# A change to a kernel

A Trainium2 kernel in raw Bass. Each change is traced through the code before it is run; then its result is given, and at the end why.

## The inputs

From the reference program:

~~~python
kernel_name = 'mk_xattn_ffn_d4_seqx_r8_65de11'
~~~

The reference program's inputs, by name, type and shape:

~~~text
x: float32 [2, 256, 512]
ctx_4096: float32 [2, 512, 512]
mask_1x1xSxS2_ff0: float32 [1, 1, 256, 512]
L0_xattn_x1_scale: float32 [1]
L0_xattn_x1_zp: float32 [1]
L0_xattn_x2_scale: float32 [1]
L0_xattn_x2_zp: float32 [1]
L0_ffn_qweight: int32 [8, 512, 16]
L0_ffn_lut4: float32 [512, 16]
L0_ffn_lut8: float32 [512, 256]
L0_ffn_bias: float32 [512]
L1_xattn_Wq_d: float32 [512, 64]
L1_xattn_W_qk: float32 [64, 512]
L1_xattn_Wkv_d: float32 [512, 32]
L1_xattn_Wv_u: float32 [32, 512]
L1_ffn_w_gate: float32 [1376, 512]
L1_ffn_w_up: float32 [1376, 512]
L1_ffn_w_down: float32 [512, 1376]
L1_ffn_s_gate: float32 [1]
L1_ffn_s_up: float32 [1]
L1_ffn_s_down: float32 [1]
L2_xattn_q_proj_w: float32 [4096, 512]
L2_xattn_k_proj_w: float32 [1024, 512]
L2_xattn_v_proj_w: float32 [1024, 512]
L2_xattn_o_proj_w: float32 [512, 4096]
L2_xattn_q_norm_w: float32 [128]
L2_xattn_k_norm_w: float32 [128]
L2_ffn_router_weight: float32 [64, 512]
L2_ffn_router_bias: float32 [64]
L2_ffn_expert_bias: float32 [64, 512]
L3_xattn_conv_w: float32 [1, 2, 7]
L3_xattn_bn_gamma: float32 [1]
L3_xattn_bn_beta: float32 [1]
L3_ffn_Wb: float32 [512, 512]
L3_ffn_bias: float32 [512]
L3_ffn_Wr: float32 [8, 512]
L3_ffn_A: float32 [8, 16, 512]
L3_ffn_Bm: float32 [8, 512, 16]
~~~

## The kernel

This version passes the check below. Parts that the changes do not touch are left out, as marked.

~~~python
from contextlib import ExitStack
import numpy as np
import concourse.bass as bass
from concourse import mybir
F32, BF16, I32, U16, F32R = mybir.dt.float32, mybir.dt.bfloat16, mybir.dt.int32, mybir.dt.uint16, mybir.dt.float32r
ALU = mybir.AluOpType
ACT = mybir.ActivationFunctionType
AX = mybir.AxisListType
P = 128
B, SEQ, D = 2, 256, 512
CTX = 512
TILES = B * SEQ // P
TPB = SEQ // P
KT = D // P
CTILES = B * CTX // P
# ... lines 16 to 19 left out
class Own:
    def __init__(self, engine, semaphore):
        self.engine, self.semaphore, self.count = engine, semaphore, 0
    def __call__(self, instruction):
        instruction.then_inc(self.semaphore, 1)
        self.count += 1
    def wait(self):
        self.engine.wait_ge(self.semaphore, self.count)
class Core:
    def __init__(self, nc, stack):
        self.nc, self.stack, self.norms, self.turned, self.label = nc, stack, 0, 0, ""
        self.used, self.stale = [], []
        sb = self.sbuf
        self.x = sb("x", [P, TILES, D], F32)
        self.xn = sb("xn", [P, TILES, D], F32)
        self.xnT = sb("xnT", [P, KT, TILES * P], F32)
        self.ctxT = sb("ctxT", [P, KT, B * CTX], F32)
        self.ident = sb("ident", [P, P], F32)
        self.ident16 = sb("ident16", [P, P], BF16)
        self.ones = sb("ones", [P, P], F32)
        self.minus_half = sb("minus_half", [P, 8], F32)
        self.stats = sb("stats", [P, TILES, 6], F32)
        self.meanvar = sb("meanvar", [P, TILES, 2], F32)
        self.varep = sb("varep", [P, TILES], F32)
        self.rstd = sb("rstd", [P, TILES], F32)
        bisection_buffers(self)
        self.bank = [stack.enter_context(nc.psum_tensor(f"bank{i}", [P, 512], F32)) for i in range(BANKS)]
        self.vown = Own(nc.vector, self.keep("vector_own"))
        self.pown = Own(nc.gpsimd, self.keep("gpsimd_own"))
        self.aown = Own(nc.scalar, self.keep("scalar_own"))
        self.variance_ready = self.keep("variance_ready")
        self.rstd_ready = self.keep("rstd_ready")
        self.xn_ready = self.keep("xn_ready")
        self.xnT_in_psum = self.keep("xnT_in_psum")
        self.down_psum = self.keep("down_psum")
        self.last_updated = self.keep("last_updated")
        self.down_scale = self.sbuf("down_scale", [P, TILES], F32)
        self.xnT_ready = self.keep("xnT_ready")
        self.x_loaded = self.keep("x_loaded")
        self.tile_variance = self.keep("tile_variance")
        self.tile_rstd = self.keep("tile_rstd")
        self.tile_xn = self.keep("tile_xn")
        self.tile_norms = 0
        self.ctxT_loaded = self.keep("ctxT_loaded")
    def sbuf(self, name, shape, dtype, stack=None, side="left"):
        return (stack or self.stack).enter_context(self.nc.sbuf_tensor(self.label + name, shape, dtype, side=side))
# ... lines 66 to 68 left out
    def begin(self, layer):
        self.label = layer.__name__ + "_"
# ... lines 71 to 74 left out
    def keep(self, name):
        return self.stack.enter_context(self.nc.semaphore(name))
def at(step, per, c):
    i, offset = step
    return per * offset + c if i is None else i * (2 * per) + (per * offset + c)
def after(step, steps=1):
    return step[0], step[1] + steps
def is_start(step):
    return step[0] is None and step[1] == 0
class LoopOwn:
    def __init__(self, engine, semaphore, i, per, base):
        self.engine, self.semaphore, self.i, self.per, self.base, self.count = engine, semaphore, i, per, base, 0
    def __call__(self, instruction):
        instruction.then_inc(self.semaphore, 1)
        self.count += 1
# ... lines 90 to 95 stand in the diff
    def __call__(self, instruction):
        instruction.then_inc(self.semaphore, 1)
        self.count += 1
    def wait(self):
        self.engine.wait_ge(self.semaphore, at(self.step, self.per, self.count))
# ... lines 101 to 103 left out
def norm_statistics(k):
    v = k.nc.vector
    for t in range(TILES):
        k.vown(v.bn_stats(k.stats[:, t, :], k.x[:, t, :]))
    k.vown.wait()
    for t in range(TILES):
        k.vown(v.bn_aggr(k.meanvar[:, t, :], k.stats[:, t, :]))
    k.vown.wait()
    v.tensor_scalar(k.varep[:, :], k.meanvar[:, :, 1], EPS, None, ALU.add).then_inc(k.variance_ready, 1)
def norm_rows(k, n, halves=None):
    v = k.nc.vector
    v.wait_ge(k.rstd_ready, n + 1)
    for t in range(TILES):
        to, source = k.xn[:, t, :], k.x[:, t, :]
        if halves is not None:
# ... lines 119 to 140 left out
def tile_norms_vector(k, n, ready=None):
    v, own = k.nc.vector, k.vown
    done = {}
    def stats(t):
        if ready is not None:
# ... lines 146 to 148 left out
    def aggregate(t):
        v.wait_ge(own.semaphore, done["s", t])
        own(v.bn_aggr(k.meanvar[:, t, :], k.stats[:, t, :]))
        done["a", t] = own.count
    def variance(t):
        v.wait_ge(own.semaphore, done["a", t])
        v.tensor_scalar(k.varep[:, t:t + 1], k.meanvar[:, t, 1:2], EPS, None, ALU.add).then_inc(k.tile_variance, 1)
    def rows(t):
# ... lines 157 to 176 left out
    v, own = k.nc.vector, k.vown
# ... lines 178 to 199 left out
class TernaryWeights:
    PIECES = [(GATE, f, P, INNER) for f in range(KT)] + [(UP, f, P, INNER) for f in range(KT)] + \
# ... lines 202 to 204 left out
    def __init__(self, k, stack, dram, scratch):
        sb = lambda name, shape, dtype: k.sbuf("tw_" + name, shape, dtype, stack)
        small = lambda name, shape, dtype: k.sbuf("tw_" + name, shape, dtype)
        self.dram, self.scratch = dram, scratch
        self.total = small("total", [P, len(self.PIECES)], F32)
        self.sums = small("sums", [P, 3], F32)
        self.bound = small("bound", [P, 2, 3], F32)
        self.winv = small("winv", [P, 3], F32)
        self.wscale = small("wscale", [P, 3], F32)
        self.scales = small("scales", [P, 3], F32)
        self.raw = sb("raw", [P, 2, PIECE], F32)
        self.rounded = sb("rounded", [P, 2, PIECE], BF16)
        names = ("scales_loaded", "zeroed", "summed", "total_psum", "totals_taken", "bounds_ready", "rounded_ready")
        self.scales_loaded, self.zeroed, self.summed, self.total_psum, self.totals_taken, self.bounds_ready, \
            self.rounded_ready = (k.keep("tw_" + x) for x in names)
        self.loaded = [k.keep(f"tw_loaded{p}") for p in range(2)]
        self.stored = [k.keep(f"tw_stored{p}") for p in range(2)]
# ... lines 222 to 225 left out
def ternary_load(k, i, loads_before):
    tw, sp = k.ternary, k.nc.sync
    w, f, rows, width = tw.PIECES[i]
# ... lines 229 to 245 left out
def ternary_sums_scalar(k, i):
    tw, a = k.ternary, k.nc.scalar
    _, _, rows, width = tw.PIECES[i]
# ... lines 249 to 252 left out
    a.activation(raw, raw, ACT.Abs, accum_out=tw.total[0:rows, i:i + 1]).then_inc(tw.summed, 1)
def ternary_sums_vector(k, i):
    tw, v = k.ternary, k.nc.vector
    _, _, rows, width = tw.PIECES[i]
# ... lines 257 to 264 left out
def ternary_bounds_vector(k, bank):
# ... lines 266 to 269 left out
        last = k.vown(v.tensor_reduce(tw.sums[:, w:w + 1], bank[:, tw.FIRST_OF[w]:tw.FIRST_OF[w + 1]], AX.X, ALU.add))
    k.vown.wait()
    v.engine_nop().then_inc(tw.totals_taken, 1)
    k.vown(v.tensor_scalar(tw.sums[:, :], tw.sums[:, :], 1.0 / (INNER * D), None, ALU.mult))
    k.vown.wait()
    k.vown(v.tensor_scalar(tw.bound[:, 0, :], tw.sums[:, :], EPS, None, ALU.add))
    k.vown(v.tensor_tensor(tw.wscale[:, :], tw.sums[:, :], tw.scales[:, :], ALU.mult))
    k.vown.wait()
    k.vown(v.reciprocal(tw.winv[:, :], tw.bound[:, 0, :]))
    k.vown(v.tensor_scalar(tw.bound[:, 1, :], tw.bound[:, 0, :], -1.0, None, ALU.mult))
    k.vown.wait()
# ... lines 281 to 284 left out
    for i, (w, f, rows, width) in enumerate(tw.PIECES):
# ... lines 286 to 296 left out
def ternary_round_sync(k):
    tw, sp = k.ternary, k.nc.sync
    count = len(tw.PIECES)
    def store(i):
        w, f, rows, width = tw.PIECES[i]
# ... lines 302 to 306 left out
        sp.dma_start(ternary_of(tw.scratch[w], w, f, rows, width, 3 * P), source).then_inc(tw.stored[n % 2], 16)
    sp.wait_ge(tw.summed, count)
# ... lines 309 to 317 left out
def layer0(k, dram):
# ... lines 319 to 323 left out
    PLANES, BITS = 4, 32
# ... lines 325 to 328 left out
    CODES = 2 ** PLANES
    OT = D // P
    with ExitStack() as s:
# ... lines 332 to 360 left out
        S_ = {x: k.sem(f"l0_{x}") for x in names}
# ... lines 362 to 364 left out
        with nc.Block(no_gpsimd_drain=True) as block:
            @block.sync
            def _(sp):
# ... lines 368 to 375 left out
                sp.dma_start(k.ctxT[:, :, :], dram["ctxT"].rearrange("(f p) r -> p f r", p=P)).then_inc(k.ctxT_loaded, 16)
# ... lines 377 to 379 left out
            def _(g):
# ... lines 381 to 414 left out
            def _(v):
# ... lines 416 to 419 left out
                def choose(o):
                    v.wait_ge(S_["leaves_ready"], o + 1)
                    if o in BY_POOL:
                        v.wait_ge(S_["leaves_pool"], list(BY_POOL).index(o) + 1)
                    left = tree[:, o % BUFFERS, :, :]
                    for level in range(1, PLANES):
                        step = 2 ** (level - 1)
                        count = CODES // 2 // (2 * step)
# ... lines 428 to 495 left out
            def _(a):
# ... lines 497 to 569 left out
            def _(pe):
# ... lines 571 to 668 left out
class ContextParts:
    def __init__(self, k, stack):
        self.parts = k.sbuf("context_parts", [P, 2, KT, B * CTX], F32R, stack, side="right")
        self.high, self.low = k.keep("context_high"), k.keep("context_low")
def context_split(k):
    c, g = k.context, k.nc.gpsimd
    for f in range(KT):
        g.tensor_copy(c.parts[:, 0, f, :], k.ctxT[:, f, :]).then_inc(c.high, 1)
        g.wait_ge(c.high, f + 1)
        g.tensor_tensor(c.parts[:, 1, f, :], k.ctxT[:, f, :], c.parts[:, 0, f, :], ALU.subtract).then_inc(c.low, 1)
class LatentWeights:
    def __init__(self, k, stack):
        sb = lambda name, shape, dtype: k.sbuf("l1_" + name, shape, dtype, stack)
        self.wq = sb("wq", [P, KT, 2 * LQ], F32)
        self.wkv = sb("wkv", [P, KT, P], F32)
        self.raw_v = sb("raw_v", [P, D], F32)
        self.raw_qk = sb("raw_qk", [P, HEADS1 * P], F32)
        self.wqk = sb("wqk", [P, 2, HEADS1 * P], F32R)
        self.wv = sb("wv", [P, D], F32R)
        self.keysT = sb("keysT", [P, B, CTX], F32R)
        self.qk_loaded, self.ctx_loaded, self.wq_loaded, self.wqk_high, self.wqk_low, self.wv_high, self.keys_psum, \
            self.keys_high = (k.keep("l1w_" + x) for x in ("qk_loaded", "ctx_loaded", "wq_loaded", "wqk_high", "wqk_low",
                                                           "wv_high", "keys_psum", "keys_high"))
# ... lines 692 to 703 left out
def layer1_attention(k, dram):
# ... lines 705 to 708 left out
    HEADS, HD = HEADS1, D // HEADS1
    SCALE = LKV ** -0.5
    QUADS = HEADS // 4
    UNITS = TILES * HEADS
# ... lines 713 to 718 left out
    with ExitStack() as s:
# ... lines 720 to 730 left out
        k.flags = k.xn[:, 3, :].bitcast(BF16).rearrange("p (j c) -> p j c", j=2)
# ... lines 732 to 735 left out
        S_ = {x: k.sem(f"l1a_{x}") for x in names}
        S, T, O, Q, X = k.bank[0:3], k.bank[3:5], k.bank[5], k.bank[6], k.bank[7]
        first = k.bank[0:2]
# ... lines 739 to 747 left out
        with nc.Block(no_gpsimd_drain=True) as block:
            @block.sync
            def _(sp):
# ... lines 751 to 753 left out
            def _(g):
# ... lines 755 to 760 left out
            def _(pe):
# ... lines 762 to 830 left out
                for b in range(B):
                    pe.wait_ge(k.xnT_ready, TILES * m + TPB * (b + 1))
                    rows = slice(b * SEQ, (b + 1) * SEQ)
# ... lines 834 to 865 left out
            def _(v):
# ... lines 867 to 920 left out
                counts = 0
# ... lines 922 to 965 left out
            def _(a):
# ... lines 967 to 971 left out
                def exponentials(u):
# ... lines 973 to 975 left out
                    a.activation(probs[:, u % 4, :], S[u % 3][:, :], ACT.Exp, bias=negmax[:, tile(u), head(u):head(u) + 1],
                                 accum_out=sums[:, tile(u), head(u):head(u) + 1]).then_inc(S_["probs_ready"], 1)
# ... lines 978 to 1012 left out
def layer1_ffn(k, dram):
# ... lines 1014 to 1020 left out
    with ExitStack() as s:
# ... lines 1022 to 1046 left out
        half = lambda h: slice(h * TPB, (h + 1) * TPB)
        G, U, T, O = k.bank[0:2], k.bank[2:4], k.bank[4:6], k.bank[6:8]
        with nc.Block(no_gpsimd_drain=True) as block:
            @block.sync
            def _(sp):
# ... lines 1052 to 1061 left out
            def _(g):
# ... lines 1063 to 1068 left out
            def _(a):
# ... lines 1070 to 1073 left out
                for t in range(TILES):
                    a.wait_ge(k.tile_xn, TILES * n + t + 1)
                    a.activation(t1[:, t, :], k.xn[:, t, :], ACT.Abs, accum_out=beta[:, t:t + 1]).then_inc(beta_ready, 1)
                x4T_copy(0)
                x4T_copy(1)
                def x8T_copy(t):
                    for half, (first, last) in enumerate(((0, 8), (8, IT))):
                        a.wait_ge(x8T_psum, 2 * t + half + 1)
                        rows = P if half == 0 else TAIL
# ... lines 1083 to 1108 left out
            def _(v):
# ... lines 1110 to 1190 left out
            def _(pe):
# ... lines 1192 to 1201 left out
                def turn8(t):
                    pe.wait_ge(x8_ready, t + 1)
                    for f in range(IT):
                        rows = P if f < IT - 1 else TAIL
                        half = f // 8
                        if f % 8 == 0 and t >= 1:
                            pe.wait_ge(x8T_ready, 2 * (t - 1) + half + 1)
# ... lines 1209 to 1226 left out
                def down(t):
# ... lines 1228 to 1231 left out
                    for f in range(IT):
                        rows = P if f < IT - 1 else TAIL
# ... lines 1234 to 1261 left out
class GroupWeights:
    def __init__(self, k, stack, dram):
        sb = lambda name, shape, dtype: k.sbuf("l2_" + name, shape, dtype, stack)
        self.sp = k.nc.sync
        self.ctxT2 = k.context.parts
        self.wq = sb("wq2", [P, 2, KT, GW2], F32R)
        self.wkv = sb("wkv2", [P, 2, KT, 2 * HD2], F32R)
        self.raw_kv = sb("raw_kv", [P, KT, 2 * HD2], F32)
        self.raw_q = sb("raw_qo", [P, KT, GW2], F32)
        self.wq_dram = dram["wqT"].rearrange("(f p) (g c) -> g p f c", p=P, c=GW2)
        self.wkv_dram = dram["wkvT"].rearrange("(f p) (g c) -> g p f c", p=P, c=2 * HD2)
        self.kv_loaded, self.q_loaded, self.kv_high, self.q_high, self.kv_low, self.q_low = (k.keep("l2w_" + x) for x in (
            "kv_loaded", "q_loaded", "kv_high", "q_high", "kv_low", "q_low"))
# ... lines 1275 to 1284 left out
        last = g.tensor_tensor(gw.wkv[:, 1, f:f + 2], gw.raw_kv[:, f:f + 2, :], gw.wkv[:, 0, f:f + 2], ALU.subtract)
# ... lines 1286 to 1290 left out
        last = g.tensor_tensor(gw.wq[:, 1, f], gw.raw_q[:, f, :], gw.wq[:, 0, f], ALU.subtract)
# ... lines 1292 to 1300 left out
def layer2_attention(k, dram):
    nc, n, gw = k.nc, k.tile_norms - 1, k.group_weights
    HEADS, GROUPS, HD, REP, GW = 32, GROUPS2, HD2, REP2, GW2
    STEPS = GROUPS * B
    UNITS = REP * TPB
    PAIRS = REP
    CHUNKS = 1 + TPB
    KV = CPB // 2
    COPIES = KV + TPB
# ... lines 1310 to 1320 stand in the diff
        wo = k.sbuf("wo2", [P, 2, REP, D], F32R, s)
        raw_o = gw.raw_q
        rows = k.xn
        k.flags = k.xn[:, 3, :].bitcast(BF16).rearrange("p (j c) -> p j c", j=2)
        masked = k.xnT[:, 0:2, :]
# ... lines 1326 to 1332 left out
        values = k.sbuf("values2", [P, 2, CTILES, HD], F32R, s)
# ... lines 1334 to 1337 left out
        probsT = k.sbuf("probsT2", [P, 2, 2, CPB, SEQ], F32R, s)
        statistics = k.stats[:, :, :].rearrange("p t s -> p (t s)")
        negmax, sums, inverse = (statistics[:, j * UNITS:(j + 1) * UNITS] for j in range(3))
        names = ("mask_loaded", "o_loaded", "o_high", "o_low", "xnT_psum", "xnT_high", "xnT_low",
                 "keyscale_ready", "stepped", "kv_psum", "q_psum", "rows_copied",
# ... lines 1343 to 1349 stand in the diff
        batch = lambda step: step[1] % B
        def group(step):
            i, offset = step
            return offset // 2 if i is None else i + offset // 2
        def kv_bank(step, j):
            return (S if is_start(step) else J)[j]
        def chunk_rows(step, c):
            return probs[:, 2, :] if is_start(step) and c == KEYS else rows[:, c, :]
        def added(step, c):
            return at(after(step), TPB, c)
        def headed(step, c):
            return at(after(step), 2, c)
        def turned(step, c):
            b, source = batch(step), R[:, :]
            if c == KEYS:
# ... lines 1365 to 1370 stand in the diff
                def load_o(group):
                    sp.dma_start(raw_o[:, :, :], wo_dram[group]).then_inc(S_["o_loaded"], 16)
                def spread_inverse(step):
                    sp.wait_ge(S_["inverse_ready"], at(step, 1, 1))
                    sp.dma_start(k.inverse_dram[:, :], inverse).then_inc(S_["inverse_stored"], 16)
                    sp.wait_ge(S_["inverse_stored"], at(step, 16, 16))
                    sp.dma_start(spread, k.inverse_dram.rearrange("q u -> (q u)").unsqueeze(0)
                                 .broadcast_to([P, P * UNITS])).then_inc(S_["spread_loaded"], 16)
                def run(step, last=False):
                    if step[1] % 2 == 1:
                        if not last:
                            sp.wait_ge(gw.kv_low, group(step) + 2)
                            gw.load_kv(group(step) + 2)
                        sp.wait_ge(gw.q_low, group(step) + 2)
                        load_o(group(step))
                        if not last:
                            sp.wait_ge(S_["o_low"], 2 * group(step) + 2)
                            gw.load_q(group(step) + 2)
                    spread_inverse(step)
# ... lines 1390 to 1397 left out
                run((None, 0))
                with sp.Fori(0, STEPS // 2 - 1) as i:
                    run((i, 1))
                    run((i, 2))
                run((None, STEPS - 1), last=True)
# ... lines 1403 to 1406 left out
            def _(g):
# ... lines 1408 to 1414 left out
                def o_weights_low(step, half):
                    heads = slice(half * REP // 2, (half + 1) * REP // 2)
                    if half == 0:
# ... lines 1418 to 1420 left out
                def norm(step, own, c):
                    g.wait_ge(S_["rows_copied"], at(step, COPIES, KV if c == KEYS else KV + c + 1))
                    g.sem_inc(S_["stepped"], 1)
# ... lines 1424 to 1430 left out
                def scale_heads(step, j):
                    heads = slice(2 * j, 2 * j + 2)
# ... lines 1433 to 1436 left out
                    factors = spread.rearrange("p (q u) -> p u q", u=UNITS)[:, 2 * TPB * j:2 * TPB * (j + 1), :]
                    g.tensor_tensor(now, now, factors, ALU.mult).then_inc(S_["mix_scaled"], 1)
                    g.wait_ge(S_["out_added"], added(after(step, -1), TPB))
                    g.wait_ge(S_["mix_scaled"], at(step, 2, j + 1))
                    g.sem_inc(S_["stepped"], 1)
                    g.tensor_copy(headsT[:, 0, heads, :], mixed[:, heads, :]).then_inc(S_["heads_high"], 1)
# ... lines 1443 to 1459 stand in the diff
                        return
# ... lines 1461 to 1467 stand in the diff
                g.sem_inc(S_["heads_low"], 2)
                own = StepOwn(g, S_["gpsimd_steps"], start, 2 * CHUNKS)
                tile_norm_gpsimd(k, n, 2)
# ... lines 1471 to 1481 stand in the diff
            @block.tensor
            def _(pe):
                def product(out, stationary, moving, half=None):
                    count = len(stationary)
                    tiles = range(count) if half is None else range(count)[half * count // 2:(half + 1) * count // 2]
                    for f in tiles:
                        for x, (a, b) in enumerate(PARTS):
                            last = pe.matmul(out, stationary[f][a], moving[f][b], start=f == 0 and x == 0,
                                             stop=f == count - 1 and x == 2)
                    return last
                def project_kv(step, j, h):
                    if j == 0 and h == 0:
                        pe.wait_ge(gw.kv_low, group(step) + 1)
                    if h == 0 and step[0] is None and step[1] == 1:
                        pe.wait_ge(S_["rows_copied"], KV + j + 1)
                    elif h == 0:
                        pe.wait_ge(S_["rows_copied"], at(after(step, -1), COPIES, KV + j + 1))
                        pe.wait_ge(S_["out_added"], added(after(step, -3), j + 1))
# ... lines 1500 to 1505 left out
                def project_q(step, t, half):
                    if half == 0 and t == 0:
                        pe.wait_ge(gw.q_low, group(step) + 1)
                    if half == 0 and not is_start(step):
                        pe.wait_ge(S_["values_low"], at(step, KV, t + 1))
                    token = (batch(step) * TPB + t) * P
                    if half == 0 and is_start(step):
                        pe.wait_ge(k.last_updated, t + 1)
                        pe.wait_ge(S_["xnT_low"], t + 1)
                    last = product(J[t][:, :],
                                   [[xnT2[:, a, f, token:token + P] for a in range(2)] for f in range(KT)],
                                   [[wq[:, b, f, :] for b in range(2)] for f in range(KT)], half)
                    if half == 1:
                        last.then_inc(S_["q_psum"], 1)
                def project_out(step, t, half, drained=None):
                    if t == 0:
                        pe.wait_ge(S_["o_low"], 2 * group(step) + half + 1)
                        pe.wait_ge(S_["heads_low"], headed(step, half + 1))
                    if half == 0 and drained is not None:
                        pe.wait_ge(S_["rows_copied"], at(drained, COPIES, KV + t + 1))
                    elif half == 0:
                        pe.wait_ge(S_["out_added"], added(after(step, -1), t + 1))
                    token = t * P
                    last = product(J[t][:, :],
                                   [[headsT[:, a, h, token:token + P] for a in range(2)] for h in range(REP)],
                                   [[wo[:, x, h, :] for x in range(2)] for h in range(REP)], half)
                    if half == 1:
                        last.then_inc(S_["out_psum"], 1)
# ... lines 1534 to 1541 left out
                def scores(step, u):
                    h, q = u // TPB, u % TPB
                    if not is_start(step) or u >= 2:
                        pe.wait_ge(S_["max_ready"], at(step, UNITS, u - 1))
# ... lines 1546 to 1553 left out
                def turn_probs(step, u):
                    if not is_start(step) or u >= 2:
                        pe.wait_ge(S_["probsT_low"], at(step, UNITS, u - 1))
                    pe.wait_ge(S_["exp_ready"], at(step, UNITS, u + 1))
# ... lines 1558 to 1561 left out
                def mix(step, p):
                    if not is_start(step) or p >= 1:
                        pe.wait_ge(S_["mix_copied"], at(step, PAIRS, p))
                    pe.wait_ge(S_["probsT_low"], at(step, UNITS, 2 * p + 2))
# ... lines 1566 to 1569 left out
                def fill(step, u, first, last):
                    following, before = after(step), after(step, -1)
# ... lines 1572 to 1586 left out
                    if not first:
                        drained = None if last else following
                        if u == 5:
                            project_out(before, 0, 0, drained)
                        if u == 6:
                            project_out(before, 0, 1, drained)
                        if u == 7:
                            project_out(before, 1, 0, drained)
                            project_out(before, 1, 1, drained)
                def run(step, first=False, last=False):
                    following, before = after(step), after(step, -1)
                    for u in range(UNITS):
                        fill(step, u, first, last)
                        turn_probs(step, u)
                        if u + 2 < UNITS:
                            scores(step, u + 2)
                        elif not last:
                            scores(following, u + 2 - UNITS)
                        if u == 0 and not first:
                            mix(before, PAIRS - 1)
                        if u == 2:
                            mix(step, 0)
                        if u == 5:
                            mix(step, 1)
                        if u == 6:
                            mix(step, 2)
                        if not last and u in (4, 5, 6):
                            turn_rows(following, TURNS[u - 4])
                start, final = (None, 0), (None, STEPS - 1)
# ... lines 1616 to 1622 left out
                pe.sem_inc(S_["kv_psum"], 1)
# ... lines 1624 to 1649 left out
            def _(a):
                def sum_squares(c, h, source):
                    return a.activation(squares[:, h, :], source, ACT.Square,
                                        accum_out=ssq[:, c, h:h + 1])
# ... lines 1654 to 1675 left out
                def rowsT_high(step, c):
                    a.wait_ge(S_["rowsT_psum"], at(step, CHUNKS, TURNS.index(c) + 1))
# ... lines 1678 to 1682 left out
                def exponentials(step, u):
                    a.wait_ge(S_["max_ready"], at(step, UNITS, u + 1))
                    if u >= 3:
                        a.wait_ge(S_["probsT_psum"], at(step, UNITS, u - 2))
                    elif not is_start(step):
                        a.wait_ge(S_["probsT_psum"], at(step, UNITS, min(u - 1, 0)))
                    a.activation(probs[:, u % 3, :], masked[:, u % 2, :], ACT.Exp, bias=negmax[:, u:u + 1],
                                 scale=-1.0, accum_out=sums[:, u:u + 1]).then_inc(S_["exp_ready"], 1)
                def probsT_high(step, u):
                    p = u // 2
                    a.wait_ge(S_["probsT_psum"], at(step, UNITS, u + 1))
# ... lines 1694 to 1697 left out
                def copy_mixed(step, p):
                    a.wait_ge(S_["mix_psum"], at(step, PAIRS, p + 1))
                    a.wait_ge(S_["heads_low"], headed(after(step, -1), p // 2 + 1))
# ... lines 1701 to 1714 left out
                def run(step, first=False, last=False):
                    following, before = after(step), after(step, -1)
                    odd = step[1] % 2 == 1
                    for u in range(UNITS):
                        if u == 1 and not first:
                            copy_mixed(before, PAIRS - 1)
                        if not last:
                            if u in (2, 3):
                                copy_kv(following, u - 2)
                            if u == 4:
                                copy_q(following, 0)
                            if u in (5, 6, 7):
                                rowsT_high(following, TURNS[u - 5])
                            if u == 5:
                                copy_q(following, 1)
                        if u in (3, 6, 7):
                            copy_mixed(step, (3, 6, 7).index(u))
                        if u + 1 < UNITS:
                            exponentials(step, u + 1)
                        elif not last:
                            exponentials(following, 0)
                        probsT_high(step, u)
                        if odd and u == 1:
                            o_weights_high(step)
                        if not odd and u == 4:
                            kv_weights_high(group(step) + 1)
                        if not odd and u in (5, 6):
                            q_weights_high(group(step) + 1, u - 5)
                start, final = (None, 0), (None, STEPS - 1)
# ... lines 1744 to 1760 left out
                run(start, first=True)
                with a.Fori(0, STEPS // 2 - 1) as i:
                    run((i, 1))
                    run((i, 2))
                run(final, last=True)
                copy_mixed(final, PAIRS - 1)
            @block.vector
            def _(v):
# ... lines 1769 to 1773 left out
                def rowsT_low(step, c):
                    v.wait_ge(S_["rowsT_high"], at(step, CHUNKS, TURNS.index(c) + 1))
# ... lines 1776 to 1781 left out
                def maximum(step, u):
                    v.wait_ge(S_["scores_psum"], at(step, UNITS, u + 1))
                    if not is_start(step) or u >= 2:
                        v.wait_ge(S_["exp_ready"], at(step, UNITS, u - 1))
                    v.sem_inc(S_["stepped"], 1)
                    v.tensor_tensor_reduce(masked[:, u % 2, :], S[u % 2][:, :], mask[:, u % TPB, :], -1.0, 3.4e38,
                                           ALU.add, ALU.min, negmax[:, u:u + 1]).then_inc(S_["max_ready"], 1)
                def invert(step):
                    v.wait_ge(S_["exp_ready"], at(step, UNITS, UNITS))
                    v.wait_ge(S_["heads_low"], headed(after(step, -1), 2))
                    v.reciprocal(inverse, sums).then_inc(S_["inverse_ready"], 1)
                def probsT_low(step, u):
                    p = u // 2
                    v.wait_ge(S_["probsT_high"], at(step, UNITS, u + 1))
                    columns = slice(u % 2 * P, (u % 2 + 1) * P)
                    v.tensor_tensor(probsT[:, 1, p % 2, :, columns], T[u % 2][:, :].rearrange("p (c q) -> p c q", c=CPB),
                                    probsT[:, 0, p % 2, :, columns], ALU.subtract).then_inc(S_["probsT_low"], 1)
                def add_out(step, t):
                    v.wait_ge(S_["out_psum"], at(step, TPB, t + 1))
                    tile = batch(step) * TPB + t
# ... lines 1802 to 1816 stand in the diff
                            rowsT_low(following, TURNS[u - 5])
                        if u + 1 < UNITS:
                            maximum(step, u + 1)
                        elif not last:
                            maximum(following, 0)
                        if not last:
                            if u in (2, 3):
                                values_low(following, u - 2)
                            if u == 5:
# ... lines 1826 to 1842 stand in the diff
                    v.tensor_tensor(xnT2[:, 1, :, t * P:(t + 1) * P], T[t % 2][:, :].rearrange("p (f c) -> p f c", f=KT),
                                    xnT2[:, 0, :, t * P:(t + 1) * P], ALU.subtract).then_inc(S_["xnT_low"], 1)
                def last_update(t):
                    v.wait_ge(k.down_psum, t + 1)
                    v.scalar_tensor_tensor(k.x[:, t, :], J[t - TPB][:, :], k.down_scale[:, t:t + 1], k.x[:, t, :],
# ... lines 1848 to 1851 left out
                turned_low(0)
                last_update(3)
                turned_low(1)
                tile_rows_vector(k, n, 2)
                tile_variance_vector(k, 3)
# ... lines 1857 to 1891 stand in the diff
    k.found = k.sbuf("found", [P, CTILES], I32)
# ... lines 1893 to 1898 stand in the diff
def row_tile(ctxT, r):
    return ctxT[:, r // B, r % B * CTX:(r % B + 1) * CTX]
def bisection_start_count(k, own, j):
    own.wait()
    for r in (2 * j, 2 * j + 1):
        own(k.nc.vector.tensor_scalar(k.flags[:, r % 2], row_tile(k.ctxT, r), 0.0, 0.0, ALU.is_ge, ALU.add,
                                      accum_out=k.counts[:, r:r + 1]))
def bisection_start_update(k, own):
    v = k.nc.vector
    bit, mask = k.bits[:, 0, :], k.bits[:, 1, :]
    own(v.memset(k.set_bit[:, :], -1))
    own(v.memset(bit, 2 ** 30))
    own.wait()
    own(v.tensor_scalar(k.flip[:, :], k.counts[:, :], float(TOPK), None, ALU.is_lt))
    own(v.tensor_scalar(k.candidate[:, :], k.set_bit[:, :], 1, None, ALU.logical_shift_right))
    own.wait()
    own(v.tensor_scalar(mask, k.flip[:, :], -1.0, None, ALU.mult))
    own.wait()
    own(v.tensor_scalar(k.found[:, :], mask, 31, None, ALU.logical_shift_left))
    own(v.tensor_tensor(mask, mask, k.candidate[:, :], ALU.bitwise_xor))
# ... lines 1919 to 1921 left out
    own(v.tensor_tensor(k.candidate[:, :], k.found[:, :], mask, ALU.bitwise_or))
FRONT_COUNTS = 2
def first_flags(k):
    return k.xnT[:, 0, :].bitcast(BF16).rearrange("p (j c) -> p j c", j=2)
def bisection_count(k, own, j, flags=None):
    own.wait()
# ... lines 1928 to 1941 stand in the diff
    own.wait()
    if piece == 0:
        for j in two:
            own(v.tensor_scalar(k.flags[:, j], row[j], limit[:, r + j:r + j + 1], 0.0, ALU.is_gt, ALU.add,
                                accum_out=k.above[:, r + j:r + j + 1]))
    if piece == 1:
        for j in two:
            own(v.tensor_scalar(row[j][:, SEQ:2 * SEQ], row[j][:, 0:SEQ], limit[:, r + j:r + j + 1], None, ALU.is_equal))
        own(v.tensor_scalar(k.left[:, r:r + 2], k.above[:, r:r + 2], -1.0, float(TOPK), ALU.mult, ALU.add))
    if piece == 2:
        for j in two:
            own(v.tensor_tensor_scan(row[j][:, 0:SEQ], row[j][:, SEQ:2 * SEQ], row[j][:, SEQ:2 * SEQ], 0.0, ALU.add, ALU.max))
    if piece == 3:
        for j in two:
            own(v.scalar_tensor_tensor(row[j][:, SEQ:2 * SEQ], row[j][:, 0:SEQ], k.left[:, r + j:r + j + 1],
                                       row[j][:, SEQ:2 * SEQ], ALU.is_le, ALU.mult))
    if piece == 4:
        for j in two:
# ... lines 1960 to 1965 stand in the diff
    own.wait()
    own(v.scalar_tensor_tensor(k.enough[:, :], k.counts[:, :], float(TOPK), k.flip[:, :], ALU.is_ge, ALU.not_equal))
    own.wait()
    own(v.tensor_tensor(k.set_bit[:, :], k.enough[:, :], bit, ALU.mult))
    own.wait()
    own(v.tensor_tensor(k.found[:, :], k.found[:, :], k.set_bit[:, :], ALU.bitwise_or))
    own(v.tensor_scalar(k.bits[:, :, :], k.bits[:, :, :], 1, None, ALU.logical_shift_right))
    own.wait()
    own(v.tensor_tensor(k.candidate[:, :], k.found[:, :], lower, ALU.bitwise_or))
TAPS = 7
HALF = TAPS // 2
def tail(k, dram):
# ... lines 1978 to 1985 left out
    with ExitStack() as s:
# ... lines 1987 to 2031 left out
        S_ = {x: k.sem(f"tail_{x}") for x in names}
# ... lines 2033 to 2036 left out
        with nc.Block(no_gpsimd_drain=True) as block:
            @block.sync
            def _(sp):
# ... lines 2040 to 2057 left out
            def _(g):
# ... lines 2059 to 2069 left out
            def _(pe):
# ... lines 2071 to 2111 left out
                for j, (blk, c) in enumerate((blk, c) for blk in (1, 0, 2) for c in range(2)):
                    first, end = max(0, 1 - blk), min(KT, KT + 1 - blk)
# ... lines 2114 to 2157 left out
                for t in range(TILES):
                    pe.matmul(last_bank(t)[:, :], lowT[:, t * P:(t + 1) * P], bm[:, :],
                              start=False, stop=True, skip_group_check=True).then_inc(S_["out_psum"], 1)
            @block.vector
            def _(v):
# ... lines 2163 to 2311 left out
                for t in range(TILES):
                    v.wait_ge(S_["out_psum"], t + 1)
                    v.tensor_tensor(k.x[:, t, :], last_bank(t)[:, :], k.x[:, t, :], ALU.add).then_inc(S_["x_done"], 1)
            @block.scalar
            def _(a):
# ... lines 2317 to 2336 left out
                for b in range(B):
                    for branch in range(BRANCHES):
                        a.wait_ge(S_["parts_ready"], 2 * b + branch + 1)
                        for f in range(KT):
                            last = a.activation(gated[:, branch, f, b, :], parts[:, branch, f, b, :], ACT.Copy,
                                                accum_out=features[:, 1, f, branch, b:b + 1])
# ... lines 2343 to 2359 left out
def build(nc, dram, out):
# ... lines 2361 to 2363 left out
    with ExitStack() as stack:
        k = Core(nc, stack)
        k.inverse_dram = inverse
        def run(*layers):
            for layer in layers:
                k.begin(layer)
                layer(k, dram)
# ... lines 2371 to 2412 left out
        for row in range(P):
# ... lines 2414 to 2422 left out
def kernel(**inputs):
# ... lines 2424 to 2429 left out
    for name, a in layout({n: _np.asarray(v) for n, v in inputs.items()}).items():
        arrays[f"in_{name}"] = a
        dram[name] = nc.dram_tensor(f"in_{name}", a.shape, _mybir.dt.from_np(a.dtype), kind="ExternalInput").ap()
# ... lines 2433 to 2435 left out
~~~

## The check

Each version is built for the chip and then run in the instruction-level simulator with its race detector on. The run must end, and the outputs must be finite and agree with the reference within bounds. A version can fail by a data race, a semaphore race, a deadlock, NaN or inf, wrong values, a read of memory that it has not written, or a refusal by the build. The simulator fills memory that was never written with NaN and refuses most reads of bytes that still belong to an earlier tile. The race detector takes semaphore waits and drains, with what follows from them, as order. Queue order serves between TensorE's matmuls and transposes, except in the row-tile case below; on another engine it does not order a compute instruction's write after an earlier compute instruction's read, whatever the distance. It also counts as data races, when nothing orders them, two engines on one PSUM bank and 32-partition quadrant, reads included; two matmuls from different row tiles of one tiling mode into one bank and quadrant; and two Pool instructions in which different Q7 cores both read or both write the same 16 partitions, the cores being counted from each operand's start partition. A wait on an engine's compute instruction covers its earlier compute instructions. Most reads of SBUF or PSUM bytes last written under another tensor's name are refused, padding included.

## Change 1, to the kernel above

~~~diff
--- before.py
+++ after.py
@@ -90,6 +90,15 @@
     def wait(self):
         value = self.base + self.count
         self.engine.wait_ge(self.semaphore, value if self.i is None else self.i * self.per + value)
+class Steps:
+    def __init__(self, engine, semaphore, step, per, first):
+        self.engine, self.semaphore, self.step, self.per, self.count = engine, semaphore, step, per, first
+    def __call__(self, instruction):
+        instruction.then_inc(self.semaphore, 1)
+        self.count += 1
+    def wait(self, but=0):
+        if self.step[0] is not None or self.count > but:
+            self.engine.wait_ge(self.semaphore, at(self.step, self.per, self.count - but))
 class StepOwn:
     def __init__(self, engine, semaphore, step, per):
         self.engine, self.semaphore, self.step, self.per, self.count = engine, semaphore, step, per, 0
@@ -1310,11 +1319,13 @@
     SCALE = HD ** -0.5
     KEYS = TPB
     TURNS = (KEYS, 0, 1)
-    CHOICE = {STEPS - 2: (0,), STEPS - 1: (2, 4, 6)}
-    OWN_START, OWN_STEP = BISECT_PER_ROUND - 2 * FRONT_COUNTS, 2 * BISECT_PER_ROUND
-    OWN_AT = {x: OWN_START + OWN_STEP * x for x in (0, 1, 2, STEPS - 3, STEPS - 2)}
-    OWN_AT[STEPS - 1] = OWN_AT[STEPS - 2] + BISECT_PER_ROUND + CHOICE_COUNT
-    OWN_END = OWN_AT[STEPS - 1] + 3 * CHOICE_COUNT
+    COUNTS_AT = (0, 3, 5, 8, 10, 13, 15, 18, 20)
+    HALF_ROUNDS = COUNTS_AT[-1] // HALF_ROWS
+    SEARCHED = 2 * (BITS - 2)
+    WHOLE, REST = divmod(SEARCHED, HALF_ROUNDS)
+    LOOPS = (WHOLE - 1) // 2
+    CHOICE = {STEPS - 4 + j: 2 * j for j in range(4)}
+    CHOICE_AT = (0, 1, 2, 3, 5)
     with ExitStack() as s:
         ctxT2, wq, wkv = gw.ctxT2, gw.wq, gw.wkv
         xnT2 = k.sbuf("xnT2", [P, 2, KT, TILES * P], F32R, s)
@@ -1343,7 +1354,7 @@
                  "gpsimd_steps", "rows_normed", "rowsT_psum", "rowsT_high", "rowsT_low", "values_high",
                  "values_low", "scores_psum", "max_ready", "exp_ready", "inverse_ready", "inverse_stored", "spread_loaded",
                  "probsT_psum", "probsT_high", "probsT_low", "mix_psum", "mix_copied", "mix_scaled", "heads_high",
-                 "heads_low", "out_psum", "out_added", "bisection")
+                 "heads_low", "out_psum", "out_added", "rows_counted", "search_updated", "choice")
         S_ = {x: k.sem(f"l2a_{x}") for x in names}
         S, T, V, R, J = k.bank[0:2], k.bank[2:4], k.bank[4], k.bank[5], k.bank[6:8]
         wo_dram = dram["woT"].rearrange("(g h p) c -> g p h c", p=P, h=REP)
@@ -1365,6 +1376,13 @@
                 return [keysT[:, part, b * CTX:(b + 1) * CTX] for part in range(2)], source
             return ([queriesT[:, part, :, c * P:(c + 1) * P] for part in range(2)],
                     source.rearrange("p (h q) -> p h q", h=REP))
+        def half_rounds(step):
+            i, offset = step
+            return HALF_ROUNDS if i is not None or offset < WHOLE else REST if offset == WHOLE else 0
+        def search_steps(j):
+            return BEGIN_STEPS + UPDATES * (2 + j)
+        def half_of(step, j):
+            return (HALF_ROUNDS * step[1] + j) % 2
         with nc.Block(no_gpsimd_drain=True) as block:
             @block.sync
             def _(sp):
@@ -1443,17 +1461,26 @@
                     g.wait_ge(S_["heads_high"], at(step, 2, j + 1))
                     g.tensor_tensor(headsT[:, 1, heads, :], mixed[:, heads, :], headsT[:, 0, heads, :], ALU.subtract)\
                      .then_inc(S_["heads_low"], 1)
+                def updates(step, j):
+                    return Steps(g, S_["search_updated"], step, UPDATES * HALF_ROUNDS, search_steps(j))
+                def update_half(step, j):
+                    if j < half_rounds(step):
+                        g.wait_ge(S_["rows_counted"], at(step, COUNTS_AT[-1], HALF_ROWS * (2 + j)))
+                        search_update(k, updates(step, j), half_of(step, j), step[1] == WHOLE and j >= REST - 2, S_["stepped"])
                 def run(step, first=False, last=False):
                     following, before = after(step), after(step, -1)
                     odd = step[1] % 2 == 1
                     own = StepOwn(g, S_["gpsimd_steps"], following, 2 * CHUNKS)
                     if not first:
+                        update_half(before, 4)
                         scale_heads(before, 0)
                         scale_heads(before, 1)
+                    update_half(step, 0)
                     if odd:
                         o_weights_low(step, 0)
                     if not last:
                         norm(following, own, KEYS)
+                    update_half(step, 1)
                     if odd:
                         o_weights_low(step, 1)
                     if last:
@@ -1461,7 +1488,9 @@
                     norm(following, own, 0)
                     if not odd:
                         kv_weights_low(step)
+                    update_half(step, 2)
                     norm(following, own, 1)
+                    update_half(step, 3)
                     if not odd:
                         q_weights_low(step)
                 start = (None, 0)
@@ -1471,11 +1500,17 @@
                 norm(start, own, KEYS)
                 tile_norm_gpsimd(k, n, 3)
                 norm(start, own, 0)
+                search_begin(k, Steps(g, S_["search_updated"], start, UPDATES * HALF_ROUNDS, 0))
+                search_update(k, updates(start, -2), 0, False, S_["stepped"])
                 norm(start, own, 1)
+                g.wait_ge(S_["rows_counted"], HALF_ROWS)
+                search_update(k, updates(start, -1), 1, False, S_["stepped"])
                 run(start, first=True)
-                with g.Fori(0, STEPS // 2 - 1) as i:
+                with g.Fori(0, LOOPS) as i:
                     run((i, 1))
                     run((i, 2))
+                for x in range(2 * LOOPS + 1, STEPS - 1):
+                    run((None, x))
                 run((None, STEPS - 1), last=True)
                 for j in range(2):
                     scale_heads((None, STEPS - 1), j)
@@ -1802,15 +1837,11 @@
                     v.tensor_tensor(k.x[:, tile, :], J[t][:, :], k.x[:, tile, :], ALU.add).then_inc(S_["out_added"], 1)
                 def run(step, first=False, last=False):
                     following, before = after(step), after(step, -1)
-                    own = LoopOwn(v, S_["bisection"], step[0], 2 * OWN_STEP, OWN_AT[step[1]])
-                    pairs = CHOICE.get(step[1], ())
-                    pieces = [(r, piece) for r in pairs for piece in range(CHOICE_PIECES)]
-                    chosen_from = 4 if step[1] == STEPS - 2 else 0 if pairs else UNITS
+                    rows = HALF_ROWS * half_rounds(step)
+                    own = Steps(v, S_["rows_counted"], step, COUNTS_AT[-1], HALF_ROWS)
                     for u in range(UNITS):
                         if u:
                             probsT_low(step, u - 1)
-                        elif not first:
-                            probsT_low(before, UNITS - 1)
                         if u == UNITS - 1:
                             invert(step)
                         if not last and u in (6, 7):
@@ -1826,17 +1857,16 @@
                                 rowsT_low(following, KEYS)
                         if not first and u == 7:
                             add_out(before, 0)
-                        if u < chosen_from:
-                            bisection_count(k, own, u % 4)
-                            if u % 4 == 3:
-                                bisection_update(k, own)
-                        else:
-                            units = UNITS - chosen_from
-                            at_u = [(x - chosen_from) * len(pieces) // units for x in (u, u + 1)]
-                            for r, piece in pieces[at_u[0]:at_u[1]]:
-                                choose_piece(k, own, r, piece)
+                        for x in range(*(min(c, rows) for c in COUNTS_AT[u:u + 2])):
+                            j, row = divmod(x, HALF_ROWS)
+                            if row == 0:
+                                v.wait_ge(S_["search_updated"], at(step, UPDATES * HALF_ROUNDS, search_steps(j - 1)))
+                            row_count(k, own, HALF_ROWS * half_of(step, j) + row)
+                        if step[1] in CHOICE and u in CHOICE_AT:
+                            choose_piece(k, choosing, CHOICE[step[1]], CHOICE_AT.index(u))
                     if not first:
                         add_out(before, 1)
+                    probsT_low(step, UNITS - 1)
                 start, final = (None, 0), (None, STEPS - 1)
                 def turned_low(t):
                     v.wait_ge(S_["xnT_high"], t + 1)
@@ -1857,35 +1887,37 @@
                 v.wait_ge(S_["mask_loaded"], 48)
                 v.scalar_tensor_tensor(keyscale[:, 0:1], weights[:, 0:1], SCALE, weights[:, 1:2], ALU.mult, ALU.mult)\
                  .then_inc(S_["keyscale_ready"], 1)
-                own = LoopOwn(v, S_["bisection"], None, 2 * OWN_STEP, 0)
+                own, choosing = Steps(v, S_["rows_counted"], start, COUNTS_AT[-1], 0), Own(v, S_["choice"])
                 values_low(start, 0)
                 values_low(start, 1)
                 tile_rows_vector(k, n, 3)
                 rowsT_low(start, KEYS)
-                for j in range(FRONT_COUNTS, 4):
-                    bisection_count(k, own, j, first_flags(k))
+                for r in range(HALF_ROWS, CTILES):
+                    row_count(k, own, r, first_flags(k))
                 rowsT_low(start, 0)
                 turned_low(2)
                 turned_low(3)
                 own.wait()
                 maximum(start, 0)
                 rowsT_low(start, 1)
-                bisection_update(k, own)
                 v.sem_inc(S_["out_added"], TPB)
                 run(start, first=True)
-                with v.Fori(0, STEPS // 2 - 2) as i:
+                with v.Fori(0, LOOPS) as i:
                     run((i, 1))
                     run((i, 2))
-                run((None, STEPS - 3))
-                run((None, STEPS - 2))
+                for x in range(2 * LOOPS + 1, STEPS - 1):
+                    if x in CHOICE:
+                        v.wait_ge(S_["search_updated"], search_steps(SEARCHED) - 4)
+                    run((None, x))
                 run(final, last=True)
-                probsT_low(final, UNITS - 1)
                 for t in range(TPB):
                     add_out(final, t)
                 v.wait_ge(S_["out_added"], TPB * (STEPS + 1))
-                v.wait_ge(S_["bisection"], OWN_END)
+                choosing.wait()
 TOPK = 154
-BISECT_PER_ROUND = 8 + 5
+BITS = 31
+HALF_ROWS = 4
+UPDATES, BEGIN_STEPS = 5, 2
 def bisection_buffers(k):
     k.flip = k.sbuf("flip", [P, CTILES], F32)
     k.counts = k.sbuf("counts", [P, CTILES], F32)
@@ -1893,6 +1925,9 @@
     k.candidate = k.sbuf("candidate", [P, CTILES], I32)
     k.bits = k.sbuf("bits", [P, 2, CTILES], I32)
     k.enough = k.sbuf("enough", [P, CTILES], F32)
+    k.sign = k.sbuf("sign", [P, CTILES], I32)
+    k.half_bit = k.sbuf("half_bit", [P, CTILES], I32)
+    k.move = k.sbuf("move", [P, CTILES], I32)
     k.set_bit = k.sbuf("set_bit", [P, CTILES], I32)
     k.above = k.sbuf("above", [P, CTILES], F32)
     k.left = k.sbuf("left", [P, CTILES], F32)
@@ -1928,14 +1963,10 @@
     for r in (2 * j, 2 * j + 1):
         own(k.nc.vector.tensor_scalar((k.flags if flags is None else flags)[:, r % 2], row_tile(k.ctxT, r), k.candidate[:, r:r + 1].bitcast(F32), 0.0,
                                       ALU.is_gt, ALU.add, accum_out=k.counts[:, r:r + 1]))
-def bisection_rounds(k, rounds):
-    for _ in range(rounds):
-        for j in range(4):
-            bisection_count(k, k.vown, j)
-        bisection_update(k, k.vown)
-    k.vown.wait()
-CHOICE_PIECES = 5
-CHOICE_COUNT = 2 + 3 + 2 + 2 + 2
+def row_count(k, own, r, flags=None):
+    own.wait(but=1)
+    own(k.nc.vector.tensor_scalar((k.flags if flags is None else flags)[:, r % 2], row_tile(k.ctxT, r), k.candidate[:, r:r + 1].bitcast(F32), 0.0,
+                                  ALU.is_gt, ALU.add, accum_out=k.counts[:, r:r + 1]))
 def choose_piece(k, own, r, piece):
     v, two, limit = k.nc.vector, (0, 1), k.found[:, :].bitcast(F32)
     row = [row_tile(k.ctxT, r + j) for j in two]
@@ -1960,6 +1991,28 @@
             own(v.tensor_tensor(row[j][:, 0:SEQ], k.flags[:, j, 0:SEQ], row[j][:, SEQ:2 * SEQ], ALU.add))
 def chosen(k, b):
     return k.ctxT[:, :, b * CTX:b * CTX + SEQ]
+def search_begin(k, own):
+    g, tested = k.nc.gpsimd, 2.0 ** (BITS - 2)
+    own(g.tensor_scalar(k.sign[:, :], k.flip[:, :], -2.0, 1.0, ALU.mult, ALU.add))
+    own(g.tensor_scalar(k.half_bit[:, :], k.flip[:, :], -tested, 0.5 * tested, ALU.mult, ALU.add))
+def search_update(k, own, half, last, stepped):
+    g, rows = k.nc.gpsimd, slice(HALF_ROWS * half, HALF_ROWS * (half + 1))
+    bit, move, candidate = (k.sign if last else k.half_bit)[:, rows], k.move[:, rows], k.candidate[:, rows]
+    own.wait()
+    g.sem_inc(stepped, 1)
+    if last:
+        own(g.tensor_scalar(move, k.counts[:, rows], float(TOPK), None, ALU.is_ge))
+    else:
+        own(g.tensor_scalar(k.above[:, rows], k.counts[:, rows], float(TOPK), -0.5, ALU.is_ge, ALU.add))
+        own.wait()
+        g.sem_inc(stepped, 1)
+        own(g.tensor_scalar(move, k.above[:, rows], 2.0, None, ALU.mult))
+    own.wait()
+    own(g.tensor_tensor(move, move, bit, ALU.mult))
+    own.wait()
+    own(g.tensor_tensor(k.found[:, rows] if last else candidate, candidate, move, ALU.add))
+    if not last:
+        own(g.tensor_scalar(bit, bit, 0.5, None, ALU.mult))
 def bisection_update(k, own):
     v = k.nc.vector
     bit, lower = k.bits[:, 0, :], k.bits[:, 1, :]
~~~

### Trace

1. Hunks in order.
 - `Steps`: a counter with `wait(but)`.
 - Constants: `COUNTS_AT`, `HALF_ROUNDS`, `SEARCHED`, `WHOLE`, `REST`, `LOOPS`, `CHOICE`, `CHOICE_AT` replace `OWN_*`.
 - Semaphores: `bisection` becomes `rows_counted`, `search_updated`, `choice`.
 - Helpers `half_rounds`, `search_steps`, `half_of`.
 - Pool: `update_half` at five places, `search_begin`, two start updates; the Pool loop becomes `LOOPS` trips plus unrolled steps.
 - Vector: `row_count` per row, `choose_piece` by step, `probsT_low(step, UNITS - 1)` moved to the end of `run`, loop bounds changed.
 - Buffers `sign`, `half_bit`, `move`; `bisection_rounds` removed; `row_count`, `search_begin`, `search_update` added.

2. Constants. CTILES = 2*512/128 = 8 and HALF_ROWS = 4, so HALF_ROUNDS = 20 // 4 = 5. SEARCHED = 2*29 = 58, WHOLE = 11, REST = 3, LOOPS = 5. UNITS = REP*TPB; the u tests up to 7 and `QUADS` of four PAIRS give UNITS = 8, so COUNTS_AT has the nine entries that `COUNTS_AT[u:u + 2]` needs. GROUPS2 is left out. `CHOICE` keys are STEPS-4 to STEPS-1. The search ends in step 11 (REST = 3), so the choice must start at step 12 or later: with STEPS = 16 the keys are 12 to 15. HEADS = 32 with REP = 4 gives GROUPS = 8 and STEPS = 16, which fits.

3. `Steps` with loops. `at(step, per, c)` for (i, 1) is 2*per*i + per + c, and for (None, x) it is per*x + c. Loop trips cover steps 1 to 10 (i = 0..4, offsets 1 and 2), then x = 11..14, then 15. Vector and Pool use the same split. The other engines keep Fori of 7 trips; their values agree because `at` counts absolute steps. `group(step)` in Pool for (None, x) gives offset // 2; for (i, 2) it gives i + 1, matching (None, 2i + 2). Consistent.

4. `half_rounds((i, 1))` is 5. For (None, 0) it is 5, for 11 it is REST = 3, for 12 and up 0. For `before` at step 11: after((None, 11), -1) = (None, 10), 5. For `before` of (i, 1): (i, 0), with i not None, 5; this is step 0 at i = 0. For step 12, before = 11: `update_half(before, 4)` has 4 < 3 false. Good. Total half rounds: 55 + 3 = 58.

5. Parity in `half_of`: (5*step[1] + j) % 2. For (i, 2) the true step is 2i + 2, and 5*2i is even, so it matches. For (i, 0) as before of (i, 1): j = 4 gives even; the true step 2i is even. Good.

6. Semaphore `rows_counted`. The front counts rows 4..7 by `row_count`; rows 0..3 are counted by `bisection_start_count` or `bisection_count` earlier, in lines left out. `own` starts at 0 and gives 4 increments. Step 0 starts at `HALF_ROWS` = 4 and adds 20, ending at 24; step 1 starts at at(1, 20, 4) = 24. Matches. Pool waits at(step, 20, 4*(2 + j)): j = 0 waits 8, which is front 4 plus the first four rows. Good. Step 11 has base 224 and counts 12, ending at 236; Pool for j = 2 waits 220 + 16 = 236. Good.

7. `search_updated`. `search_begin` adds 2 from first 0. `search_update` with `updates(start, -2)` begins at search_steps(-2) = 2 + 0 = 2. Non-last increments: `above`, `move`, multiply, add, bit halving = 5. So 2, 7, 12 mark the starts for j = -2, -1, 0. Step 1 starts at 25 + 12 = 37, after j = 0..4 from 12. Consistent. Last updates at step 11, j = 1 and 2: `step[1] == WHOLE and j >= REST - 2`. Last increments are 3 (is_ge, multiply, add). Two last ones therefore lose 4 in total.

8. The j = 2 update in step 11 starts at count 25*11 + 12 + 10 = 297, but the preceding j = 1 was last and yielded 3, so the actual semaphore is 292 + 3 = 295. `own.wait()` in `search_update` then waits search_updated >= 297. Question: can this be met? Step 11, j = 0: first = 275 + 2 + 5*2 = 287, adds 5 to reach 292. j = 1: first = 275 + 2 + 15 = 292, wait 292 met, adds 3: 295. j = 2: first = 275 + 2 + 20 = 297, and `own.wait()` waits 297 while the semaphore holds 295. Nobody else increments `search_updated`: Pool is the only writer through `Steps(g, S_["search_updated"], ...)`.

9. Checking that j = 1 is really last. `j >= REST - 2` is j >= 1 with REST = 3, and `step[1] == WHOLE` holds at (None, 11). BITS is 31 here, but `BITS` must be resolved: inside `layer0` a local `PLANES, BITS = 4, 32` stands, and it is local to that function. `layer2_attention` uses the module's BITS = 31. So SEARCHED = 2*29 = 58, 58 divmod 5 = (11, 3).

10. The Vector side expects `search_steps(SEARCHED) - 4` = 2 + 5*60 - 4 = 298 final. Actual count: 2 + 5*58 + 3*2 = 298, since 60 updates include two last of 3. That is consistent with the increments found: 295 + 3 = 298. So the end total is right, and the start count of the second last update, and with it its entry wait, is at issue. Following step 8 through every reader: Pool stops at that wait in its program order, inside `update_half(step, 2)` of (None, 11). It never reaches `norm(following, own, 1)`, so the rows the tensor engine needs for step 12 never come. Vector waits at x = 12 for 298 and the rest stall behind.

12. Could Pool meet j = 1 as non-last instead? The call passes `step[1] == WHOLE and j >= REST - 2`, and step[1] is 11 only for the unrolled call; `(i, 1)` and `(i, 2)` have offsets 1 and 2. So exactly j = 1 and j = 2 are last, one for each half (half_of(11, 1) = 56 % 2 = 0, half_of(11, 2) = 57 % 2 = 1). The short first one is certain.

13. Remaining places, races first. `row_count` waits with `but=1`; flags column r % 2 was last written two counts back, which the wait covers. Step 0's first wait needs rows_counted 3, held. Update j reads `counts` of its half after the wait on 4*(2 + j); the Vector's overwrite at j + 2 waits search_steps(j + 1), which is update j finished. `candidate` is read by count j + 2 after the same wait. Closed by `v.wait_ge(S_["search_updated"], ...)`.

14. `search_begin` reads `k.flip`, and the first update reads `counts` rows 0 to 3 with no new wait on Vector. Their producers are in earlier or left-out lines; the `norm` and `tile_norm_gpsimd` waits before them may cover these. The deciding lines are left out.

15. The moved `probsT_low(step, 7)` now stands after `maximum(following, 0)` and `add_out(before, 1)`. Scalar's `probsT_high(step, 7)` follows `exponentials(following, 0)`, which needs only max_ready, issued before. `add_out(before, 1)` needs `project_out` at u = 7, issued before `turn_probs(step, 7)`. No cycle here.

16. New Pool operands are SBUF tensors, among them `k.move` I32, `k.half_bit` I32, `k.above` F32. Magnitudes are powers of two or candidates passing an all-int32 add, which the Trainium skill's GPSIMD page calls exact on Pool. No PSUM operand appears.

17. Weighing: the wait in step 8 asks for 297 when the only incrementing engine holds 295 and is itself the waiter, on every schedule. The possible ordering gap of step 14 is unproven. The forecast is a hang in step 11 of the layer 2 attention.

Verdict before the run: it deadlocks (chance of passing: 5 in 100).

### Result

The version deadlocked.

~~~text
DeadlockException: Deadlock detected!
simulate(): machine quiescent with 15 timeline(s) still parked — deadlock:
  Core 0: PL waits for an instruction of its own.
  The program has branches, so an instruction said to be still to come may never run.
  Core 0: PL is stuck at I-3872 (EventSemaphore, just before kernel.py:2004): l2a_search_updated (Sem196) is 295 and must be >= 297. PL I-3873 (TensorScalarPtr, kernel.py:2004) would add 1, but comes 1 instruction after this wait, on the same engine; 2 more instructions would add to it.
  Core 0: PE is stuck at I-4669 (Matmult, kernel.py:1575): l2a_rows_normed (Sem183) is 38 and must be >= 39. PL I-3884 (TensorTensor, kernel.py:1447) would add 1, but comes 7 instructions after I-3872, where PL is stuck; 9 more instructions would add to it.
  Core 0: DVE is s
~~~

## Trying a fix

Step 8 found this fault. PL is stuck at I-3872 because `l2a_search_updated` is 295 and must be >= 297. PE, at 38 of 39 on `l2a_rows_normed`, only waits on PL, and the DVE line is cut. The repair must start update `j == REST - 1` of step `WHOLE` 2 lower; `search_steps(SEARCHED) - 4` already gives 298.

~~~diff
--- before.py
+++ after.py
@@ -1463,5 +1463,6 @@
                      .then_inc(S_["heads_low"], 1)
                 def updates(step, j):
-                    return Steps(g, S_["search_updated"], step, UPDATES * HALF_ROUNDS, search_steps(j))
+                    short = UPDATES - 3 if step[1] == WHOLE and j == REST - 1 else 0
+                    return Steps(g, S_["search_updated"], step, UPDATES * HALF_ROUNDS, search_steps(j) - short)
                 def update_half(step, j):
                     if j < half_rounds(step):
~~~

With the patch the second last update waits for 295, which the first one supplies, and its three instructions wait for 296 and 297 and end at 298, the count that Vector awaits before the choice. Vector's waits in step 11 reach only 292, so they need no change. No buffer or instruction is added. The remaining risk is a fault hidden behind the stall, in the choice or in the values, or an order resting on left-out lines. Chance of passing: 85 in 100.

The patched version passed the check.

The run confirms that 295 lets Pool finish step 11 and that Vector's wait for 298 is met. The patched version was not run on a chip. The patch cures the fault by correcting the count; it adds no order and gives up no overlap or part of the change. No other printed start count follows a short update: with `REST` = 3, only j = 2 does.

## Why change 1 failed

A start value computed as a multiple of `UPDATES` holds only if every earlier call made that many increments; a call after a short one must start lower by the difference. The rule comes from the code's arithmetic and the message. Before the change, Vector alone searched, counting from `OWN_AT`. A chip would hang too (not run): the Trainium skill's page on debugging hangs names unsatisfiable semaphore waits as a cause.

The trace in hindsight. The forecast was right, and step 8 decided it.

Three side claims are false. Step 2's "`QUADS` of four PAIRS" is no ground for UNITS: `QUADS` stands in `layer1_attention`, and layer 2 has `PAIRS = REP`. Step 10's "Vector waits at x = 12 for 298" fails: at u = 7 of step 11, `rowsT_low(following, TURNS[u - 5])` already needs the rows that Pool never norms. Step 15's "needs only max_ready" omits the `probsT_psum` wait, with `min(u - 1, 0)` = -1 at u = 0.

Step 14 rested on left-out lines. The patched version passes the race check, which clears that doubt for the simulator only. REP and the group count in step 2 were inferred.

To carry over. When start counts of a per-iteration semaphore are computed as a fixed number of increments per call, and some calls take a shorter branch, recount the start value of every call after a short one, even where the final total is already corrected.
